# A full-attention layer followed by looped windowed-attention and feed-forward layers

A Trainium2 kernel in raw Bass, and a series of changes to it. Each change is traced through the code, then its result is given.

The kernel runs a full-attention phase over all batches and then a phase that loops over `L` layers of windowed attention, layer norm and a gated feed-forward part. In each phase an `order` text weaves the steps of several batches, and every engine walks that text, running only the steps for which it has a handler. PE multiplies into PSUM slots, ACT takes exponentials and copies, DVE reduces and normalises, Pool does elementwise sums and masking, and SP issues the DMAs. Slots are ordered by one `full` and one `free` semaphore each, and SBUF buffers by named signals whose `at` and `before` counts are computed from the batch number. In the layers phase `l1` finds row maxima with queries on partitions, `l2` recomputes the scores with keys on partitions and subtracts those maxima, and `pv` multiplies the exponentials in four rotating `Pl` tiles with the values.

## The inputs

The reference program's inputs, by name, type and shape:

~~~text
L0_attn_x: float32 [16, 512, 256]
L0_attn_w_qkv: float32 [768, 256]
L0_attn_w_out: float32 [256, 256]
L0_ffn_wqkv: float32 [2, 256, 1536]
L0_ffn_q_scale: float32 [2, 64]
L0_ffn_k_scale: float32 [2, 64]
L0_ffn_wo: float32 [2, 512, 256]
L0_ffn_ln_g: float32 [2, 256]
L0_ffn_ln_b: float32 [2, 256]
L0_ffn_w1: float32 [2, 256, 1364]
L0_ffn_b1: float32 [2, 1364]
L0_ffn_w2: float32 [2, 682, 256]
L0_ffn_b2: float32 [2, 256]
~~~

## The kernel

This version passes the check below. Parts that the changes do not touch are left out, as marked.

~~~python
from contextlib import ExitStack
import numpy as np
import concourse.bass as bass
from concourse import mybir
ALU = mybir.AluOpType
ACT = mybir.ActivationFunctionType
AX = mybir.AxisListType
F32, F16, BF16, I32 = mybir.dt.float32, mybir.dt.float16, mybir.dt.bfloat16, mybir.dt.int32
P = 128
WSCALE = 1024.0
KBOOST = 32.0
EPS = 1e-5
NORM_MIN = 1e-12
MASKED = -1e30
MAGIC = float(0x5F3759DF)
class Signal:
    def __init__(self, sem, name, per):
        self.sem, self.name, self.per, self.seen = sem, name, per, {}
    def up(self, I, n=1):
        self.seen[I.id] = self.seen.get(I.id, 0) + n
        return self.sem, n
    def at(self, I, n):
        return self.sem, I.b * self.per + (n + 1)
    def now(self, I):
        return self.at(I, self.seen[I.id])
    def before(self, I, k):
        return self.sem, (I.b - (k - 1)) * self.per + 1
class Inst:
    def __init__(self, id, par, add, first=False):
        self.id, self.par, self.add, self.first, self.b = id, par, add, first, None
class Section:
    def __init__(self, name, steps, loop=None):
        self.name, self.steps, self.loop = name, steps, loop
# ... lines 34 to 73 left out
class Phase:
    def __init__(self, nc, ctx, name, counts, pools, sections, tiles_of, outer=1, slow={}):
# ... lines 76 to 80 left out
        self.full = {s: ctx.enter_context(nc.semaphore(f"{name}_full_{s}")) for s in slots}
        self.free = {s: ctx.enter_context(nc.semaphore(f"{name}_free_{s}")) for s in slots}
    def new_signal(self, name):
        s = Signal(self.ctx.enter_context(self.nc.semaphore(f"{self.name}_{name}")), name,
# ... lines 85 to 104 left out
class Walk:
    def __init__(self, phase, eng, batches_per_outer=0):
        self.ph, self.eng, self.bpo = phase, eng, batches_per_outer
    def run(self, steps, layer=None):
        for sec in self.ph.sections:
            if sec.loop:
                with self.eng.Fori(sec.loop[0], sec.loop[1]) as i:
                    self.body(sec, steps, i, layer)
            else:
                self.body(sec, steps, None, layer)
# ... lines 115 to 136 left out
    def is_free(self, *key):
        s, _, frees, _ = self.ph.plan.tile[(self.sec.name, self.I.id) + key]
        return At((self.ph.free[s], self._count(s, frees, 1) + 1), frees)
    def is_drained(self, *key):
        s, _, frees, n_free = self.ph.plan.tile[(self.sec.name, self.I.id) + key]
        return At((self.ph.free[s], self._count(s, frees + n_free, 1) + 1), frees + n_free)
    def wait(self, a, b):
        if a[0] is b[0]:
            self.eng.wait_ge(*max(a, b, key=lambda at: at.count))
        else:
            self.eng.wait_ge(*a)
            self.eng.wait_ge(*b)
    def fills(self, *key):
        return self.ph.full[self.slot(*key)], 1
    def frees(self, *key):
        return self.ph.free[self.slot(*key)], 1
    def slot(self, *key):
        return self.ph.plan.tile[(self.sec.name, self.I.id) + key][0]
def rsqrt(dve, link, v, y, t):
    link(dve.tensor_scalar(t.bitcast(I32), v.bitcast(I32), 1, None, ALU.logical_shift_right))
    link(dve.tensor_scalar(y.bitcast(I32), t.bitcast(I32), -1.0, MAGIC, ALU.mult, ALU.add))
# ... lines 158 to 184 left out
def stop(sp, at, held):
    sp.wait_ge(*at)
    sp.sem_inc(held, 1)
def identities(pool, done, mats):
# ... lines 189 to 191 left out
    for m in mats:
        pool.affine_select(out=m[:], in_=m[:], compare_op=ALU.not_equal, fill=1.0, base=0,
                           pattern=[[-1, P]], channel_multiplier=1).then_inc(done, 1)
def full_attention_phase(nc, counts, x, w_qkv, w_out, out, attn_res):
    B, T, D = x.shape
    NT, NC = T // P, D // P
    H = 16
    DH = D // H
    HG = 4
    NG = H // HG
    VW = P // HG
    SW = 4 * DH + 2
    cos, sin = rope_tables(T, DH)
    cos_d = nc.inline_tensor(cos, name="rope_cos").ap()
    sin_d = nc.inline_tensor(sin, name="rope_sin").ap()
    last = B - 1
    order = """T.M2,3,0 T.M2,3,1 T.MV,3,0 B.M1,0 B.M1,1 T.MV,3,1 T.M2,3,2 B.M1,2 T.MV,3,2 T.M2,3,3 B.M1,3 T.MV,3,3
               B.M1,4 B.MM,0 T.MO,3 B.M1,5 T.MT B.M1,6 T.MP A.LX
               B.M2,0,0 B.M1,7 B.M2,0,1 B.MV,0,0 B.M1,8 B.MM,1 B.M2,0,2 B.MV,0,1 A.LN,0 B.M2,0,3 B.MV,0,2 B.M1,9 A.LN,1
               B.MV,0,3 B.M2,1,0 B.M1,10 A.LN,2 A.LS B.MO,0 B.M2,1,1 B.MV,1,0 A.XT
               B.M1,11 B.M2,1,2 B.MV,1,1 B.MM,2 B.M1,12 A.MQ,0 B.M2,1,3 B.MV,1,2 B.M1,13 A.MQ,1 B.MV,1,3 A.SS,0 B.M1,14 B.MO,1
               B.M2,2,0 A.MS,0 A.SS,1 B.M2,2,1 B.MV,2,0 B.M1,15 A.MQ,2 A.MS,1 B.M2,2,2 B.MV,2,1 A.SS,2 A.MQ,3 B.MM,3
               B.M2,2,3 B.MV,2,2 A.MS,2 A.SS,3 B.MV,2,3 B.MO,2 A.MS,3"""
    def a(name, par, add, first=False):
        return Inst(name, par, add, first)
    sections = [
        Section("start", woven(order, A=a("A_0", 0, lambda i: 0, True))),
        Section("first", woven(order, B=a("B_0", 0, lambda i: 0), A=a("A_1", 1, lambda i: 1))
                + woven(order, B=a("B_1", 1, lambda i: 1), T=a("T_0", 0, lambda i: 0), A=a("A_2", 0, lambda i: 2))),
        Section("pairs", woven(order, B=a("B_even", 0, lambda i: i * 2), T=a("T_odd", 1, lambda i: i * 2 - 1),
                               A=a("A_odd", 1, lambda i: i * 2 + 1))
                + woven(order, B=a("B_odd", 1, lambda i: i * 2 + 1), T=a("T_even", 0, lambda i: i * 2),
                        A=a("A_even", 0, lambda i: i * 2 + 2)), loop=(1, B // 2 - 1)),
        Section("end", woven(order, B=a("B_14", 0, lambda i: last - 1), T=a("T_13", 1, lambda i: last - 2),
                             A=a("A_15", 1, lambda i: last))
# ... lines 227 to 244 left out
    with ExitStack() as ctx:
        def sb(name, shape, dt):
            return ctx.enter_context(nc.sbuf_tensor("m_" + name, shape, dt))
        ph = Phase(nc, ctx, "m", counts, pools, sections, tiles_of)
        psum = {s: ctx.enter_context(nc.psum_tensor("m_" + s, [P, 1024], F32)) for s in pools["pair"]}
        psum |= {s: ctx.enter_context(nc.psum_tensor("m_" + s, [P, 512], F32)) for s in pools["acc"]}
# ... lines 251 to 261 left out
        QT, KT = [[sb(f"{n}{p}", [P, H, T], F16) for p in range(2)] for n in ("QT", "KT")]
# ... lines 263 to 265 left out
        OT = [sb(f"OT{r}", [P, T], F32) for r in range(2)]
# ... lines 267 to 281 left out
        w_loaded, zeroed = [ctx.enter_context(nc.semaphore("m_" + n)) for n in ("w_loaded", "zeroed")]
        w_hi, const_done = [ctx.enter_context(nc.semaphore("m_" + n)) for n in ("w_hi", "const_done")]
        sp_held = ctx.enter_context(nc.semaphore("m_sp_held"))
        w_lo, ident_done = [ctx.enter_context(nc.semaphore("m_" + n)) for n in ("w_lo", "ident_done")]
# ... lines 286 to 378 left out
        def _(act):
            w = Walk(ph, act)
            act.wait_ge(w_loaded, 16)
            act.activation(wq_h[:], stage_q, ACT.Copy, scale=WSCALE).then_inc(w_hi, 1)
            act.wait_ge(w_loaded, 32)
            act.activation(wo_h[:], stage_o, ACT.Copy, scale=WSCALE).then_inc(w_hi, 1)
            act.wait_ge(const_done, 6)
            act.wait_ge(zeroed, 5)
            def xt(I):
                act.wait_ge(*w.is_full("XT"))
                act.activation(xT_h[:].rearrange("p c t -> p (c t)"), psum[w.slot("XT")][:, :], ACT.Copy)\
                    .then_inc(*xT_h_ready.up(I))
            def mq(I, t):
                act.wait_ge(*w.is_full("MQ", t))
                act.activation(vm[I.par][:, t, :, 0:DH],
                               psum[w.slot("MQ", t)][:, 2 * D:3 * D].rearrange("p (h d) -> p h d", h=H),
                               ACT.Copy, scale=1 / WSCALE).then_inc(*w.frees("MQ", t))
            def ms(I, t):
                act.wait_ge(*w.is_full("MSk", t))
                act.activation(KT[I.par][0:4 * DH + 1, :, t * P:(t + 1) * P],
                               psum[w.slot("MSk", t)][:, :].bitcast(F16)[0:4 * DH + 1, :].rearrange("p (h t) -> p h t", h=H),
                               ACT.Copy).then_inc(*w.frees("MSk", t))
                if t == NT - 1:
                    act.activation(mark_a[:], mark_in[:], ACT.Copy).then_inc(*kv_ready.up(I))
            def mmax(I, g):
                act.wait_ge(*w.is_full("MM", g))
                act.wait_ge(*mrow_done.at(I, 16 * g))
                act.activation(mT[:], psum[w.slot("MM", g)][:, :].bitcast(F16)[0:HG, 0:T], ACT.Copy)\
                    .then_inc(*w.frees("MM", g))
            def m2(I, g, kt):
                n = g * NT + kt
                if n >= 2 and (n - 2) % NT < NT - 1:
                    g2, kt2 = divmod(n - 2, NT)
                    if g2 == NG - 1:
                        act.wait_ge(*pv_last.at(I, kt2 + 1))
                    else:
                        act.wait_ge(*pv_done.at(I, g2 * (NT - 1) + kt2 + 1))
                for u in range(HG // 2):
                    act.wait_ge(*w.is_full("M2", g, kt, u))
                    act.activation(Pr[kt % 2][:, 2 * u:2 * u + 2, :].rearrange("p h t -> p (h t)"),
                                   psum[w.slot("M2", g, kt, u)][:, :], ACT.Exp)\
                        .then_inc(*w.frees("M2", g, kt, u))
            def mv_(I, g, kt):
                if kt < NT - 1:
                    return
                act.wait_ge(*w.is_full("MV", g))
                act.activation(OT[g % 2][:], psum[w.slot("MV", g)][:, :], ACT.Copy)\
                    .then_inc(*w.frees("MV", g))
            def mt(I):
                act.wait_ge(*w.is_full("MT"))
                act.activation(oT_h[:].rearrange("p c t -> p (c t)"), psum[w.slot("MT")][:, :], ACT.Copy)\
                    .then_inc(*oT_h_ready.up(I))
            w.run({"XT": xt, "MQ": mq, "MS": ms, "MM": mmax, "M2": m2, "MV": mv_, "MT": mt})
# ... lines 432 to 450 left out
            def ln(I, part):
                def link(ins):
                    ins.then_inc(*ln_link.up(I))
                    dve.wait_ge(*ln_link.now(I))
                (ln_statistics, ln_rsqrt, ln_apply)[part](I, link)
# ... lines 456 to 494 left out
                def part(st, i):
                    return st[r][:, :, i * DH:(i + 1) * DH]
                src = rc[r][:].rearrange("p (i h d) -> p i h d", i=2, h=H)
                def two(st, i, step):
                    return st[r][:, :, 0:4 * DH].rearrange("p h (s d) -> p h s d", s=4)[:, :, i:i + step + 1:step, :]
# ... lines 500 to 543 left out
        def _(pool):
            w = Walk(ph, pool)
            identities(pool, ident_done, (ident, identf))
            def mq(I, t):
                pool.wait_ge(*w.is_drained("MQ", t))
                pool.tensor_tensor(rc[t % 2][:], rc[t % 2][:], rs[t % 2][:], ALU.add).then_inc(*summed.up(I))
            w.run({"MQ": mq})
        @block.sync
        def _(sp):
            hold = lambda at: stop(sp, at, sp_held)
            w = Walk(ph, sp)
            ph.start_credits(sp)
            sp.dma_start(stage_q, w_qkv.rearrange("(c p) n -> p c n", p=P)).then_inc(w_loaded, 16)
            sp.wait_ge(w_loaded, 16)
            sp.dma_start(stage_o, w_out.rearrange("(c p) n -> p c n", p=P)).then_inc(w_loaded, 16)
            sp.wait_ge(w_loaded, 32)
            sp.dma_start(cos_t[:], cos_d.rearrange("(t p) i d -> p t i d", p=P)).then_inc(w_loaded, 16)
            sp.dma_start(sin_t[:], sin_d.rearrange("(t p) i d -> p t i d", p=P)).then_inc(w_loaded, 16)
            def lx(I):
                if I.id not in ("A_0", "A_1"):
                    hold(res_ready.before(I, 2))
                sp.dma_start(xin[I.par][:], x_v[I.b]).then_inc(*x_loaded.up(I, 16))
            def ls(I):
                hold(xn_ready.at(I, NT))
                sp.dma_start(out_v[I.b], xn[:]).then_inc(*xn_stored.up(I, 16))
            def mmax(I, g):
                hold(w.is_drained("MM", g))
                sp.dma_start(QT[I.par][4 * DH:4 * DH + 1, g * HG:(g + 1) * HG, :], mT[:]).then_inc(*mrow_done.up(I, 16))
            def mp(I):
                hold(w.is_drained("MP"))
                sp.dma_start(res_v[I.b], res[:]).then_inc(*res_stored.up(I, 16))
            w.run({"LX": lx, "LS": ls, "MM": mmax, "MP": mp})
            end = Inst("after", 0, None)
            end.b = B
            hold(xn_stored.at(end, 0))
            hold(res_stored.at(end, 0))
    return ph.measured()
def layers_phase(nc, counts, wqkv, q_scale, k_scale, wo, ln_g, ln_b, w1, b1, w2, b2, out, attn_res):
    B, T, D = out.shape
    L = wqkv.shape[0]
    NT, NC = T // P, D // P
    W = P
    INNER = wo.shape[1]
    H = 8
    DH = INNER // H
    NP_ = H // 2
    HID = w2.shape[1]
    NF = -(-HID // P)
    TAIL = HID - (NF - 1) * P
    NK = 2 * (NT - 1) * W + W
    base_cos, base_sin = xpos_tables(T, DH, W, 8.0)
    cos_d = nc.inline_tensor(base_cos, name="xpos_cos").ap()
    sin_d = nc.inline_tensor(base_sin, name="xpos_sin").ap()
    last_only = np.zeros((L, 1), np.float32)
    last_only[L - 1] = 1.0
    last_only_d = nc.inline_tensor(last_only, name="last_only").ap()
    RS = 13
    order = """A.XT F.W1,0 A.QK,0 F.W1,1 F.H1,0 A.XR N.LX A.SQ,0 A.QK,1 A.HI,0 F.H1,1 F.W1,2 A.SH,0
               A.SQ,1 A.QK,2 A.HI,1 A.ST,0 F.H1,2 F.W1,3 A.SH,1 A.SQ,2 A.QK,3 A.HI,2 A.ST,1 F.H1,3 F.W1,4 A.SH,2 F.W1,5
               F.W2,0 A.HI,3 A.SQ,3 A.SH,3 F.W2,1 A.ST,2 A.ST,3 F.H1,4 F.H1,5
               A.L1,0 A.L1,1 A.L1,2 A.L1,3 A.L1,4 A.L1,5 A.L1,6 A.L1,7 F.W2,2 A.LM N.LN
               A.L2,0 A.L2,1 A.L2,2 A.L2,3 A.PV,0 A.L2,4 A.RD,0 N.LS A.L2,5 A.PV,1 A.RX,0 A.L2,6 A.RD,1 A.OL,0 N.ZB A.L2,7
               A.PV,2 A.RX,1 A.RD,2 A.OL,1 A.PV,3 N.XH A.RX,2 A.WO,0 A.RD,3 A.OL,2 A.WO,1 A.RX,3 A.WO,2 A.OL,3 A.WO,3"""
    a = lambda n, add: Inst(n, 0, add)
    prep = a("prep", lambda i: 0)
    sections = [
        Section("weights", [("WB", prep)]),
        Section("first", woven(order, A=a("A_first", lambda i: 0))),
        Section("second", woven(order, A=a("A_second", lambda i: 1), N=a("N_second", lambda i: 0))),
# ... lines 613 to 635 left out
    with ExitStack() as ctx:
        def sb(name, shape, dt):
            return ctx.enter_context(nc.sbuf_tensor("f_" + name, shape, dt))
        ph = Phase(nc, ctx, "f", counts, pools, sections, tiles_of, outer=L, slow={"QK": 2.5})
        psum = {s: ctx.enter_context(nc.psum_tensor("f_" + s, [P, 1024], F32)) for s in pools["pair"]}
# ... lines 641 to 659 left out
        QT, KH, KL = qkt[:, 0], qkt[:, 1], qkt[:, 2]
# ... lines 661 to 665 left out
        X = [sb(f"X{r}", [P, NT, 2, DH], F32) for r in range(2)]
# ... lines 667 to 671 left out
        xh = sb("xh", [P, NT, D], F32)
        xhT_h, xhT_l = sb("xhT_h", [P, NC, T], F16), sb("xhT_l", [P, NC, T], F16)
        G, hp_ = [[sb(f"{n}{r}", [P, T], F32) for r in range(2)] for n in ("G", "hp")]
        hT_h, hT_l = sb("hT_h", [P, NF, T], F16), sb("hT_l", [P, NF, T], F16)
        ar, xr = sb("ar", [P, NT, D], F32), sb("xr", [P, NT, D], F32)
        mark_v, mark_p = sb("mark_v", [1, 1], F32), sb("mark_p", [1, 1], F32)
        mark_l = sb("mark_l", [1, H], F32)
        mark_x, mark_h = sb("mark_x", [1, 1], F32), sb("mark_h", [1, 1], F32)
        flat = qkt[:].rearrange("p a h t -> p (a h t)").bitcast(F32)
        n_q = NC * 3 * INNER
        st_q = flat[:, 0:n_q].rearrange("p (c n) -> p c n", c=NC)
        st_1 = flat[:, n_q:n_q + NC * 2 * HID].rearrange("p (c n) -> p c n", c=NC)
        st_2 = hT_h[:].rearrange("p f t -> p (f t)").bitcast(F32).rearrange("p (f n) -> p f n", f=NF)
        st_o = u[0][:].rearrange("p (f n) -> p f n", f=NP_)
        S = ph.new_signal
        w_loaded, w_hi, w_lo, w1_scaled, tables_done = S("w_loaded"), S("w_hi"), S("w_lo"), S("w1_scaled"), S("tables_done")
        x_loaded, xT_h_ready, sq_ready, q_link = S("x_loaded"), S("xT_h_ready"), S("sq_ready"), S("q_link")
        bt_used, u_ready, hi_ready, lo_link, stack_ready = S("bt_used"), S("u_ready"), S("hi_ready"), S("lo_link"), S("stack_ready")
        den_link, x_ready, oT_h_ready, oT_l_ready = S("den_link"), S("x_ready"), S("oT_h_ready"), S("oT_l_ready")
        x1_ready, shifted, ar_loaded, xb_ready, z_ready = S("x1_ready"), S("shifted"), S("ar_loaded"), S("xb_ready"), S("z_ready")
        ln_link, xh_ready, xhT_h_ready = S("ln_link"), S("xh_ready"), S("xhT_h_ready")
        g_ready, hh_ready, hl_ready, y_stored = S("g_ready"), S("hh_ready"), S("hl_ready"), S("y_stored")
        q_lo_ready, hs_ready, masked = S("q_lo_ready"), S("hs_ready"), S("masked")
        xT_ready, xhT_ready, xr_loaded = S("xT_ready"), S("xhT_ready"), S("xr_loaded")
        sp_held = ctx.enter_context(nc.semaphore("f_sp_held"))
        const_done, mask_zero, mask_done = [ctx.enter_context(nc.semaphore("f_" + n)) for n in ("const_done", "mask_zero", "mask_done")]
        N_CONST, N_MASK = 7, 9
        out_v = out.rearrange("b (t p) d -> b p t d", p=P)
        res_v = attn_res.rearrange("b (t p) d -> b p t d", p=P)
        block = ctx.enter_context(nc.Block())
        def layer_inst(layer):
            I = Inst("layer", 0, None)
            I.b = layer
            return I
        def rows(f):
            return P if f < NF - 1 else TAIL
        def hidden(g, f):
            return slice(g * HID + f * P, g * HID + f * P + rows(f))
        @block.tensor
        def _(pe):
# ... lines 712 to 714 left out
            def weight_bias(I):
                K = layer_inst(w.layer)
                pe.wait_ge(*w_loaded.at(K, w_loaded.per))
                pe.wait_ge(*w.is_free("WB"))
                for g in range(2):
                    for f in range(NF):
                        for c in range(NC):
                            mm = pe.matmul(psum[w.slot("WB")][0:rows(f), g * NF + f:g * NF + f + 1],
                                           st_1[:, c, hidden(g, f)], lnb[:, c:c + 1], start=(c == 0), stop=(c == NC - 1))
                mm.then_inc(*w.fills("WB"))
                pe.wait_ge(*w_lo.at(K, 4))
                pe.wait_ge(*tables_done.at(K, 4))
            def to_columns(key, src, ready):
                pe.wait_ge(*ready)
                pe.wait_ge(*w.is_free(key))
                for c in range(NC):
                    for t in range(NT):
                        mm = pe.transpose(psum[w.slot(key)][:, c * T + t * P:c * T + (t + 1) * P],
                                          src[:, t, c * P:(c + 1) * P], identf[:])
                mm.then_inc(*w.fills(key))
            def xt(I):
                to_columns("XT", xs, x_loaded.at(I, 16))
            def qk(I, t):
                pe.wait_ge(*xT_ready.at(I, 1))
                for key, cols in (("QK", (0, INNER)), ("V", (2 * INNER,))):
                    pe.wait_ge(*w.is_free(key, t))
                    for i, n0 in enumerate(cols):
                        for c in range(NC):
# ... lines 743 to 747 left out
            def st(I, t):
                r = t % 2
                for key, ready, parts in (("STa", q_lo_ready, (qst, khh)), ("STb", stack_ready, (kll,))):
                    pe.wait_ge(*ready.at(I, t + 1))
                    pe.wait_ge(*w.is_free(key, t))
                    ps = psum[w.slot(key, t)][:, :].bitcast(F16)
                    for i, m in enumerate(parts):
# ... lines 755 to 757 left out
            def l1(I, h):
                w.wait(w.is_drained("STa", NT - 1), w.is_free("L1", h))
                ps = psum[w.slot("L1", h)]
                for n in range(NT):
# ... lines 762 to 764 left out
                    mm = pe.matmul(ps[:, (2 * n + lo) * W:2 * (n + 1) * W], QT[:, h, n * W:(n + 1) * W],
                                   KH[:, h, (n - 1 + lo) * W:(n + 1) * W], start=False, stop=True, skip_group_check=True)
                mm.then_inc(*w.fills("L1", h))
            def lm(I):
                w.wait(w.is_drained("L1", H - 1), w.is_free("LM"))
                ps = psum[w.slot("LM")][:, :].bitcast(BF16)
                for t in range(NT):
                    mm = pe.transpose(ps[0:H, t * P:(t + 1) * P], negm[:, t, :], identb[:])
                mm.then_inc(*w.fills("LM"))
            def l2(I, h):
                w.wait(w.is_drained("LM"), w.is_free("L2", h))
                ps = psum[w.slot("L2", h)]
                for j in range(NT):
                    n = min(2 * W, T - j * W)
                    dst = ps[:, 2 * j * W:2 * j * W + n]
                    q = slice(j * W, j * W + n)
                    pe.matmul(dst, sel[:, h, :], mT[:, q], start=True, stop=False, skip_group_check=True)
                    pe.matmul(dst, KH[:, h, j * W:(j + 1) * W], QT[:, h, q], start=False, stop=False, skip_group_check=True)
                    mm = pe.matmul(dst, KL[:, h, j * W:(j + 1) * W], QT[:, h, q], start=False, stop=True, skip_group_check=True)
                mm.then_inc(*w.fills("L2", h))
            def pv(I, hp):
                pe.wait_ge(*masked.at(I, 2 * (2 * hp + 2)))
                pe.wait_ge(*w.is_free("PV", hp))
                ps = psum[w.slot("PV", hp)]
                for j in range(NT):
                    n = min(2 * W, T - j * W)
                    for i in range(2):
                        h = 2 * hp + i
                        pe.matmul(ps[i * DH:(i + 1) * DH, j * W:j * W + n], vl[:, j, h * DH:(h + 1) * DH],
                                  Pl[h % 4][:, 2 * j * W:2 * j * W + n], start=(j == 0), stop=(j == NT - 1), skip_group_check=True)
                for i in range(2):
                    pe.matmul(ps[i * DH + 32:i * DH + 64, T:T + W], zeros[:, 0:32], zeros[:, :], start=True, stop=False,
                              skip_group_check=True)
                for j0 in range(0, NT, 2):
                    for i in range(2):
                        for j in (j0, j0 + 1):
                            n = min(2 * W, T - j * W)
                            r0 = i * DH + 32 * (j % 2)
                            mm = pe.matmul(ps[r0:r0 + 32, T + j * W:T + j * W + n], ones[:],
                                           Pl[(2 * hp + i) % 4][:, 2 * j * W:2 * j * W + n], start=(j == 0), stop=(j >= NT - 2),
                                           skip_group_check=True)
                mm.then_inc(*w.fills("PV", hp))
            def rd(I, hp):
                w.wait(w.is_drained("PV", hp), w.is_free("RD", hp))
                for t in range(NT):
                    mm = pe.transpose(psum[w.slot("RD", hp)][:, t * P:(t + 1) * P], od[hp % 2][:, 1, t * P:(t + 1) * P], identf[:])
                mm.then_inc(*w.fills("RD", hp))
            def rx(I, hp):
                pe.wait_ge(*x_ready.at(I, hp + 1))
                pe.wait_ge(*w.is_free("RX", hp))
                for t in range(NT):
                    mm = pe.transpose(psum[w.slot("RX", hp)][:, t * P:(t + 1) * P],
                                      X[hp % 2][:, t].rearrange("p i d -> p (i d)"), identf[:])
                mm.then_inc(*w.fills("RX", hp))
            def to_rows(key, tiles, cs, n_k, parts, w_h, w_l):
                for t in tiles:
# ... lines 821 to 826 left out
            def wo_(I, c):
                pe.wait_ge(*oT_l_ready.at(I, c + 1))
                if c == 0:
                    pe.wait_ge(*w.is_free("WO"))
                mm = to_rows("WO", range(NT), (c,), NP_, (oT_h, oT_l), wo_h, wo_l)
                if c == NP_ - 1:
                    mm.then_inc(*w.fills("WO"))
            def xh_(I):
                to_columns("XH", xh, xh_ready.at(I, 1))
            def w1_(I, f):
                pe.wait_ge(*xhT_ready.at(I, 1))
                pe.wait_ge(*w.is_free("W1", f))
                for g in range(2):
                    for c in range(NC):
                        for k, (a_, b_) in enumerate(((w1_h, xhT_h), (w1_l, xhT_h), (w1_h, xhT_l))):
                            mm = pe.matmul(psum[w.slot("W1", f)][0:rows(f), g * T:(g + 1) * T], a_[:, c, hidden(g, f)], b_[:, c, :],
                                           start=(c == 0 and k == 0), stop=(c == NC - 1 and k == 2))
                mm.then_inc(*w.fills("W1", f))
            def w2_(I, part):
                if part == 0:
                    pe.wait_ge(*w.is_free("W2"))
# ... lines 848 to 855 left out
        def _(act):
            w = Walk(ph, act, B)
            act.wait_ge(const_done, N_CONST)
            def weight_hi(I):
                K = layer_inst(w.layer)
# ... lines 861 to 899 left out
            def l2(I, h):
                act.wait_ge(*w.is_full("L2", h))
                act.activation(Pl[h % 4][:], psum[w.slot("L2", h)][:, 0:NK], ACT.Exp, scale=1 / KBOOST).then_inc(*w.frees("L2", h))
            def pv(I, hp):
                act.wait_ge(*w.is_full("PV", hp))
                act.activation(od[hp % 2][:].rearrange("p a t -> p (a t)"), psum[w.slot("PV", hp)][:, :], ACT.Copy)\
                    .then_inc(*w.frees("PV", hp))
# ... lines 907 to 927 left out
        def _(dve):
# ... lines 929 to 940 left out
            def weights(I):
                K = layer_inst(w.layer)
# ... lines 943 to 978 left out
            def qk(I, t):
                def link(ins):
                    ins.then_inc(*q_link.up(I))
                    dve.wait_ge(*q_link.now(I))
                ps = psum[w.slot("QK", t)]
                dve.wait_ge(*sq_ready.at(I, t + 1))
                link(dve.tensor_reduce(ss[:], sq[:].rearrange("p (h d) -> p h d", d=DH), AX.X, ALU.add))
                link(dve.tensor_scalar(ss[:], ss[:], (NORM_MIN * WSCALE) ** 2, None, ALU.max))
                if t >= 2:
                    dve.wait_ge(*q_lo_ready.at(I, t - 1))
                dve.tensor_tensor(u[t % 2][:].rearrange("p (i h d) -> p i h d", i=2, h=H),
                                  ps[:, :].rearrange("p (i h d) -> p i h d", i=2, h=H),
# ... lines 991 to 993 left out
                for i in range(2):
                    ins = dve.tensor_tensor(
# ... lines 996 to 998 left out
                        ALU.mult)
                ins.then_inc(*w.frees("QK", t))
                if t > 0:
                    dve.wait_ge(*u_ready.at(I, t))
                rsqrt(dve, link, ss[:], rn[:], rt[:])
            def sh(I, t):
# ... lines 1005 to 1007 left out
                dve.tensor_tensor(kll[r][:, :, 0:DH], src[:, 1], khh[r][:, :, 0:DH], ALU.subtract).then_inc(*lo_link.up(I))
                dve.wait_ge(*lo_link.now(I))
                dve.tensor_copy(kll[r][:, :, DH:2 * DH], kll[r][:, :, 0:DH]).then_inc(*stack_ready.up(I))
            def l1(I, h):
                dve.wait_ge(*w.is_full("L1", h))
                dve.tensor_reduce(negm[:, :, h], psum[w.slot("L1", h)][:, :].rearrange("p (n k) -> p n k", n=NT),
                                  AX.X, ALU.max, negate=True).then_inc(*w.frees("L1", h))
            def rd(I, hp):
                dve.wait_ge(*w.is_full("RD", hp))
                dve.tensor_reduce(den[:], psum[w.slot("RD", hp)][:, 0:T].rearrange("p (t i e r) -> p t i e r", t=NT, i=2, e=2)[:, :, :, :, 0],
                                  AX.X, ALU.add).then_inc(*w.frees("RD", hp))
                dve.wait_ge(*w.is_drained("RD", hp))
                dve.reciprocal(rden[:], den[:]).then_inc(*den_link.up(I))
                dve.wait_ge(*den_link.now(I))
                dve.tensor_copy(X[hp % 2][:], rden[:].unsqueeze(3).to_broadcast([P, NT, 2, DH])).then_inc(*x_ready.up(I))
            def rx(I, hp):
                dve.wait_ge(*w.is_full("RX", hp))
                dve.tensor_tensor(o[hp % 2][:], psum[w.slot("RX", hp)][:, 0:T], od[hp % 2][:, 0, :], ALU.mult)\
                    .then_inc(*w.frees("RX", hp))
            def ol(I, hp):
                dve.wait_ge(*oT_h_ready.at(I, hp + 1))
                dve.tensor_tensor(oT_l[:, hp, :], o[hp % 2][:], oT_h[:, hp, :], ALU.subtract).then_inc(*oT_l_ready.up(I))
            def wo_(I, c):
                if c < NP_ - 1:
                    return
                dve.wait_ge(*w.is_full("WO"))
                dve.wait_ge(*xr_loaded.at(I, 16))
                dve.wait_ge(*shifted.before(I, 1))
                dve.wait_ge(*xb_ready.before(I, 1))
                dve.scalar_tensor_tensor(x1[:].rearrange("p t d -> p (t d)"), psum[w.slot("WO")][:, :], 1 / WSCALE,
                                         xr[:].rearrange("p t d -> p (t d)"), ALU.mult, ALU.add).then_inc(*w.frees("WO"))
                dve.memset(mark_v[:], 0.0).then_inc(*x1_ready.up(I))
            def zb(I):
                dve.wait_ge(*xb_ready.at(I, 1))
                dve.wait_ge(*ar_loaded.at(I, 16))
                dve.scalar_tensor_tensor(xb[:].rearrange("p t d -> p (t d)"), ar[:].rearrange("p t d -> p (t d)"), is_last[:, 0:1],
                                         xb[:].rearrange("p t d -> p (t d)"), ALU.mult, ALU.add).then_inc(*z_ready.up(I))
            def ln(I):
                def link(ins):
                    ins.then_inc(*ln_link.up(I))
                    dve.wait_ge(*ln_link.now(I))
                dve.wait_ge(*shifted.at(I, 32))
                for t in range(NT):
                    dve.bn_stats(stats[:, t, 0, :], x1[:, t, 0:D // 2])
                    ins = dve.bn_stats(stats[:, t, 1, :], x1s[:, t, :])
                link(ins)
                dve.memset(mark_v[:], 0.0)
                for t in range(NT):
                    ins = dve.bn_aggr(mv[:, t, :], stats[:, t].rearrange("p a s -> p (a s)"))
                link(ins)
                link(dve.tensor_scalar(var[:], mv[:, :, 1], EPS, None, ALU.add))
                rsqrt(dve, link, var[:], rstd[:], tmp[:])
                for t in range(NT):
                    for i, src in enumerate((x1[:, t, 0:D // 2], x1s[:, t, :])):
                        ins = dve.tensor_scalar(xh[:, t, i * (D // 2):(i + 1) * (D // 2)], src, mv[:, t, 0:1], rstd[:, t:t + 1],
                                                ALU.subtract, ALU.mult)
                ins.then_inc(*xh_ready.up(I))
            def xh_(I):
                dve.wait_ge(*xhT_h_ready.at(I, 1))
                dve.tensor_tensor(xhT_l[:].rearrange("p c t -> p (c t)"), psum[w.slot("XH")][:, :],
                                  xhT_h[:].rearrange("p c t -> p (c t)"), ALU.subtract).then_inc(*w.frees("XH"))
                dve.memset(mark_h[:], 0.0).then_inc(*xhT_ready.up(I))
            def w1_(I, f):
                n = rows(f)
                if f >= 2:
                    dve.wait_ge(*hl_ready.at(I, f - 1))
                dve.wait_ge(*g_ready.at(I, f + 1))
                dve.scalar_tensor_tensor(hp_[f % 2][0:n, :], psum[w.slot("W1", f)][0:n, 0:T], bias[0:n, 0, f:f + 1],
                                         G[f % 2][0:n, :], ALU.add, ALU.mult).then_inc(*w.frees("W1", f))
            def w2_(I, part):
                if part < 2:
                    return
                dve.wait_ge(*w.is_full("W2"))
                dve.wait_ge(*z_ready.at(I, 1))
                dve.scalar_tensor_tensor(xb[:].rearrange("p t d -> p (t d)"), psum[w.slot("W2")][:, :], 1 / WSCALE,
                                         xb[:].rearrange("p t d -> p (t d)"), ALU.mult, ALU.add).then_inc(*w.frees("W2"))
            with dve.Fori(0, L) as layer:
                w.run({"WB": weights, "XT": xt, "QK": qk, "SH": sh, "L1": l1, "RD": rd, "RX": rx, "OL": ol, "WO": wo_,
                       "LN": ln, "ZB": zb, "XH": xh_, "W1": w1_, "W2": w2_}, layer)
        @block.gpsimd
        def _(pool):
            w = Walk(ph, pool, B)
            mats = (ident, identb, identf, sel, masks, mask0)
            for m in mats:
                pool.memset(m[:], 0.0).then_inc(mask_zero, 1)
            pool.wait_ge(mask_zero, len(mats))
            for m in (ident, identb, identf):
                pool.affine_select(out=m[:], in_=m[:], compare_op=ALU.not_equal, fill=1.0, base=0,
                                   pattern=[[-1, P]], channel_multiplier=1).then_inc(mask_done, 1)
            pool.affine_select(out=sel[:], in_=sel[:], compare_op=ALU.not_equal, fill=1.0, base=0,
                               pattern=[[-1, H], [0, P]], channel_multiplier=1).then_inc(mask_done, 1)
            pool.affine_select(out=masks[:, 0, :], in_=masks[:, 0, :], compare_op=ALU.is_ge, fill=MASKED, base=0,
                               pattern=[[1, P]], channel_multiplier=-1).then_inc(mask_done, 1)
            pool.memset(mask0[:, 0, :], MASKED).then_inc(mask_done, 1)
            for m in (masks, mask0):
                pool.affine_select(out=m[:, 1, :], in_=m[:, 1, :], compare_op=ALU.is_ge, fill=MASKED, base=0,
                                   pattern=[[-1, P]], channel_multiplier=1).then_inc(mask_done, 1)
            pool.memset(mark_p[:], 0.0).then_inc(mask_done, 1)
            def qk(I, t):
                r = t % 2
                pool.wait_ge(*w.is_drained("QK", t))
                pool.tensor_tensor(u[r][:], u[r][:], bt[:], ALU.add).then_inc(*bt_used.up(I))
                pool.wait_ge(*bt_used.now(I))
                pool.wait_ge(*q_link.at(I, RS * (t + 1)))
                pool.tensor_tensor(u[r][:].rearrange("p (h d) -> p h d", d=DH), u[r][:].rearrange("p (h d) -> p h d", d=DH),
                                   rn[:].unsqueeze(2).to_broadcast([P, 2 * H, DH]), ALU.mult).then_inc(*u_ready.up(I))
            def sq_(I, t):
                r = t % 2
                pool.wait_ge(*hi_ready.at(I, t + 1))
                pool.tensor_tensor(qst[r][:, :, DH:2 * DH], u[r][:, 0:INNER].rearrange("p (h d) -> p h d", h=H),
                                   qst[r][:, :, 0:DH], ALU.subtract).then_inc(*q_lo_ready.up(I))
            def h1(I, f):
                n = rows(f)
                pool.wait_ge(*hs_ready.at(I, f + 1))
                pool.tensor_tensor(hT_l[0:n, f, :], hp_[f % 2][0:n, :], hT_h[0:n, f, :], ALU.subtract).then_inc(*hl_ready.up(I))
            def l2(I, h):
                pool.wait_ge(*w.is_drained("L2", h))
                pool.tensor_tensor(mark_l[:, h:h + 1], mark_p[:], mark_p[:], ALU.add)
                own = Pl[h % 4][:].rearrange("p (j k) -> p j k", k=W)[:, 0:2 * NT - 1:2, :]
                nxt = Pl[h % 4][:].rearrange("p (j k) -> p j k", k=W)[:, 1:2 * NT - 1:2, :]
                pool.affine_select(out=own, in_=own, compare_op=ALU.is_ge, fill=0.0, base=0,
                                   pattern=[[0, NT], [1, W]], channel_multiplier=-1).then_inc(*masked.up(I))
                pool.affine_select(out=nxt, in_=nxt, compare_op=ALU.is_ge, fill=0.0, base=0,
                                   pattern=[[0, NT - 1], [-1, W]], channel_multiplier=1).then_inc(*masked.up(I))
            def ls(I):
                pool.wait_ge(*x1_ready.at(I, 1))
                pool.wait_ge(*y_stored.at(I, 0))
                pool.tensor_tensor(xb[:], x1[:], b2_t[:].unsqueeze(1).to_broadcast([P, NT, D]), ALU.add).then_inc(*xb_ready.up(I))
            with pool.Fori(0, L) as layer:
                w.run({"QK": qk, "SQ": sq_, "H1": h1, "L2": l2, "LS": ls}, layer)
        @block.sync
        def _(sp):
            hold = lambda at: stop(sp, at, sp_held)
            w = Walk(ph, sp, B)
            ph.start_credits(sp)
            def weights(I):
                K = layer_inst(w.layer)
                layer = w.layer
                done = Inst("layer_before", 0, None)
                done.b = layer * B
                hold(y_stored.at(done, 0))
                sp.wait_ge(const_done, N_CONST)
                def load(dst, src):
                    sp.dma_start(dst, src, allow_slow_non_contiguous=True).then_inc(*w_loaded.up(K, 16))
                for c in range(NC):
                    load(st_1[:, c, :], w1[layer][c * P:(c + 1) * P, :])
                load(lnb[:], ln_b[layer].rearrange("(c p) -> p c", p=P))
                load(lng[:], ln_g[layer].rearrange("(c p) -> p c", p=P))
                for g in range(2):
                    load(b1_t[:, g, 0:NF - 1], b1[layer][g * HID:g * HID + (NF - 1) * P].rearrange("(f p) -> p f", p=P))
                    load(b1_t[0:TAIL, g, NF - 1:NF], b1[layer][g * HID + (NF - 1) * P:(g + 1) * HID].rearrange("(p o) -> p o", o=1))
                load(st_q, wqkv[layer].rearrange("(c p) n -> p c n", p=P))
                load(st_o, wo[layer].rearrange("(c p) n -> p c n", p=P))
                load(st_2[:, 0:NF - 1, :], w2[layer][0:(NF - 1) * P, :].rearrange("(f p) n -> p f n", p=P))
                load(st_2[0:TAIL, NF - 1, :], w2[layer][(NF - 1) * P:HID, :])
                load(cos_t[:], cos_d.rearrange("(t p) i d -> p t i d", p=P))
                load(sin_t[:], sin_d.rearrange("(t p) i d -> p t i d", p=P))
                load(qk_scale[:, 0, :], q_scale[layer].partition_broadcast(P))
                load(qk_scale[:, 1, :], k_scale[layer].partition_broadcast(P))
                load(b2_t[:], b2[layer].partition_broadcast(P))
                load(is_last[:], last_only_d[layer].partition_broadcast(P))
            def xt(I):
                hold(xT_ready.before(I, 1))
                sp.dma_start(xs[:], out_v[I.local]).then_inc(*x_loaded.up(I, 16))
            def xr_(I):
                hold(x1_ready.before(I, 1))
                sp.dma_start(xr[:], out_v[I.local]).then_inc(*xr_loaded.up(I, 16))
            def lx(I):
                hold(x1_ready.at(I, 1))
                hold(xh_ready.before(I, 1))
                sp.dma_start(x1s[1:P, :, :], x1[0:P - 1, :, D // 2:D]).then_inc(*shifted.up(I, 16))
                sp.dma_start(x1s[0:1, 1:NT, :], x1[P - 1:P, 0:NT - 1, D // 2:D]).then_inc(*shifted.up(I, 16))
                hold(z_ready.before(I, 1))
                sp.dma_start(ar[:], res_v[I.local]).then_inc(*ar_loaded.up(I, 16))
            def w2_(I, part):
                if part < 2:
                    return
                hold(w.is_drained("W2"))
                sp.dma_start(out_v[I.local], xb[:]).then_inc(*y_stored.up(I, 16))
            with sp.Fori(0, L) as layer:
                w.run({"WB": weights, "XT": xt, "XR": xr_, "LX": lx, "W2": w2_}, layer)
            end = Inst("after", 0, None)
            end.b = L * B
            hold(y_stored.at(end, 0))
    return ph.measured()
def program(nc, counts, x, w_qkv, w_out, wqkv, q_scale, k_scale, wo, ln_g, ln_b, w1, b1, w2, b2, out):
    attn_res = nc.dram_tensor("attn_res", x.shape, F32, kind="Internal").ap()
    found = full_attention_phase(nc, counts, x, w_qkv, w_out, out, attn_res)
    return found | layers_phase(nc, counts, wqkv, q_scale, k_scale, wo, ln_g, ln_b, w1, b1, w2, b2, out, attn_res)
_INS = ["L0_attn_x", "L0_attn_w_qkv", "L0_attn_w_out", "L0_ffn_wqkv", "L0_ffn_q_scale", "L0_ffn_k_scale", "L0_ffn_wo",
        "L0_ffn_ln_g", "L0_ffn_ln_b", "L0_ffn_w1", "L0_ffn_b1", "L0_ffn_w2", "L0_ffn_b2"]
_TRANSPOSED = ("L0_attn_w_qkv", "L0_attn_w_out")
def kernel(**inputs):
# ... lines 1201 to 1203 left out
    def build(counts):
        nc = bacc.Bacc("TRN2", target_bir_lowering=False, num_devices=1)
        args = [nc.dram_tensor("in_" + n, arrays[n].shape, mybir.dt.from_np(arrays[n].dtype), kind="ExternalInput").ap()
                for n in _INS]
        out = nc.dram_tensor("out", arrays["L0_attn_x"].shape, F32, kind="ExternalOutput").ap()
# ... lines 1209 to 1214 left out
~~~

## The check

Each version is built for the chip and then run in the instruction-level simulator with its race detector on. The run must end, and the outputs must be finite and agree with the reference within bounds. A version can fail by a data race (a PSUM bank conflict among them), a semaphore race, a deadlock, NaN or inf, wrong values, a read of memory that it has not written, or a refusal by the build. The simulator fills memory that was never written with NaN and refuses most reads of bytes that still belong to an earlier tile.

## Change 1, to the kernel above

~~~diff
--- before.py
+++ after.py
@@ -675,7 +675,7 @@
         hT_h, hT_l = sb("hT_h", [P, NF, T], F16), sb("hT_l", [P, NF, T], F16)
         ar, xr = sb("ar", [P, NT, D], F32), sb("xr", [P, NT, D], F32)
         mark_v, mark_p = sb("mark_v", [1, 1], F32), sb("mark_p", [1, 1], F32)
-        mark_l = sb("mark_l", [1, H], F32)
+        mark_l = sb("mark_l", [1, 1], F32)
         mark_x, mark_h = sb("mark_x", [1, 1], F32), sb("mark_h", [1, 1], F32)
         flat = qkt[:].rearrange("p a h t -> p (a h t)").bitcast(F32)
         n_q = NC * 3 * INNER
@@ -1122,7 +1122,7 @@
                 pool.tensor_tensor(hT_l[0:n, f, :], hp_[f % 2][0:n, :], hT_h[0:n, f, :], ALU.subtract).then_inc(*hl_ready.up(I))
             def l2(I, h):
                 pool.wait_ge(*w.is_drained("L2", h))
-                pool.tensor_tensor(mark_l[:, h:h + 1], mark_p[:], mark_p[:], ALU.add)
+                pool.tensor_tensor(mark_l[:], mark_p[:], mark_p[:], ALU.add)
                 own = Pl[h % 4][:].rearrange("p (j k) -> p j k", k=W)[:, 0:2 * NT - 1:2, :]
                 nxt = Pl[h % 4][:].rearrange("p (j k) -> p j k", k=W)[:, 1:2 * NT - 1:2, :]
                 pool.affine_select(out=own, in_=own, compare_op=ALU.is_ge, fill=0.0, base=0,
~~~

The scratch buffer `mark_l` shrinks from `[1, H]` to `[1, 1]`, and the Pool `l2` writes the same single element for every head instead of one column per head. Two things are to be checked: whether successive `tensor_tensor` writes to `mark_l` are ordered against each other by a wait, and whether no other code depends on a separate `mark_l` column per head.

For each head Pool issues `pool.wait_ge(*w.is_drained("L2", h))`, the `tensor_tensor` into `mark_l` and two `affine_select` calls. Only the selects carry an increment, on `masked`, and Pool never waits for it. The order runs `A.L2,0 A.L2,1 A.L2,2 A.L2,3 A.PV,0`, so Pool has no other step between heads 0 and 1.

Head 1's wait counts the free by ACT's exponential of head 1. That exponential waits for PE's `l2`, which waits for `LM` and a free slot; PE first asks for `masked`, at 4, in `pv(0)`. Nothing in head 1's wait therefore follows from head 0's Pool work. The Trainium skill's "GPSIMD Engine Reference" says that consecutive Pool instructions are no barrier between Q7 cores, and the race detector asks for a wait: both now write the same element, and no wait orders the second write against the first.

`mark_l` appears only in its allocation and this write, so no code needs a column per head. Both writes store 0.0 and nothing reads them, so a chip would not be harmed; the race detector still refuses the pair.

Verdict: it fails with a data race.

Result: the version failed with a data race.

~~~text
RaceCondition: Single-core race (core 0)
WRITE(f_mark_l) without proper synchronization with prior op WRITE(f_mark_l) which is Pool instruction #101, but this WRITE is only synchronized with Pool instructions through #100.
Prior Instruction I-12508 :  PL TensorTensor wait:S[f_free_p2]>=R[Pool_tmp_12505] out=[dt.float32@f_mark_l_set:[[1, 1], [1, 1]]] in=[dt.float32@f_mark_p_set:[[1, 1], [1, 1]], dt.float32@f_mark_p_set:[[1, 1], [1, 1]]] op=AluOpType.add 
Current Instruction I-12514 :  PL TensorTensor wait:S[f_free_p1]>=R[Pool_tmp_12511] out=[dt.float32@f_mark_l_set:[[1, 1], [1, 1]]] in=[dt.float32@f_mark_p_set:[[1, 1], [1, 1]], dt.float32@f_mark_p_set:[[1, 1], [1, 1]]] op=AluOpType.add 
~~~

## Change 2, to the kernel above

~~~diff
--- before.py
+++ after.py
@@ -774,11 +774,13 @@
             def l2(I, h):
                 w.wait(w.is_drained("LM"), w.is_free("L2", h))
                 ps = psum[w.slot("L2", h)]
+                mk = masks[:].rearrange("p a k -> p (a k)")
                 for j in range(NT):
                     n = min(2 * W, T - j * W)
                     dst = ps[:, 2 * j * W:2 * j * W + n]
                     q = slice(j * W, j * W + n)
-                    pe.matmul(dst, sel[:, h, :], mT[:, q], start=True, stop=False, skip_group_check=True)
+                    pe.matmul(dst, identb[:], mk[:, 0:n], start=True, stop=False, skip_group_check=True)
+                    pe.matmul(dst, sel[:, h, :], mT[:, q], start=False, stop=False, skip_group_check=True)
                     pe.matmul(dst, KH[:, h, j * W:(j + 1) * W], QT[:, h, q], start=False, stop=False, skip_group_check=True)
                     mm = pe.matmul(dst, KL[:, h, j * W:(j + 1) * W], QT[:, h, q], start=False, stop=True, skip_group_check=True)
                 mm.then_inc(*w.fills("L2", h))
~~~

In the tensor engine's `l2`, a matmul of `identb` with `masks` now opens each accumulation, and the `sel` matmul adds to it instead of starting it. Two things are to be checked: whether `masks`, with keys on partitions and queries on columns, masks the same entries as Pool's `affine_select` calls, and whether every later matmul into `dst` accumulates on the columns that `start=True` opened.

In `l2` the stationary operand is a key block of `KH` and the moving one is `QT`, so partitions are keys of block `j` and columns are queries of blocks `j` and `j + 1`. `masks[:, 0, :]` is built with `pattern=[[1, P]]` and `channel_multiplier=-1`: 0 where query ≥ key, `MASKED` elsewhere, the test of the select on `own`. `masks[:, 1, :]` keeps key ≥ query, the test on `nxt`. `identb` copies these rows, and the exponential of −1e30/32 is 0, the value the selects write. Pool built `masks` before its first `sq_`, whose `q_lo_ready` PE awaits in `st` ahead of `l2`; each Q7 core finishes its share of one instruction before it starts the next, and `sq_` completes only when all eight cores have.

All four matmuls name one `dst` of 128 partitions and `n` columns, 256 or, for `j = 3`, 128; `mk[:, 0:n]` has that width. The first sets the written bits there, so the other three add. Blocks 0 and 1 share a bank, as do 2 and 3. By the Trainium skill's "PSUM — Partial Sum Buffer" a starting matmul clears the bank's bits but not its data, and the earlier block's chain has ended by then.

Verdict: it passes the check.

Result: the version passed the check.

## Change 3, on top of change 2

This one passes the check and is taken as given; later changes start from it.

~~~diff
--- before.py
+++ after.py
@@ -207,10 +207,11 @@
     last = B - 1
     order = """T.M2,3,0 T.M2,3,1 T.MV,3,0 B.M1,0 B.M1,1 T.MV,3,1 T.M2,3,2 B.M1,2 T.MV,3,2 T.M2,3,3 B.M1,3 T.MV,3,3
                B.M1,4 B.MM,0 T.MO,3 B.M1,5 T.MT B.M1,6 T.MP A.LX
-               B.M2,0,0 B.M1,7 B.M2,0,1 B.MV,0,0 B.M1,8 B.MM,1 B.M2,0,2 B.MV,0,1 A.LN,0 B.M2,0,3 B.MV,0,2 B.M1,9 A.LN,1
-               B.MV,0,3 B.M2,1,0 B.M1,10 A.LN,2 A.LS B.MO,0 B.M2,1,1 B.MV,1,0 A.XT
-               B.M1,11 B.M2,1,2 B.MV,1,1 B.MM,2 B.M1,12 A.MQ,0 B.M2,1,3 B.MV,1,2 B.M1,13 A.MQ,1 B.MV,1,3 A.SS,0 B.M1,14 B.MO,1
-               B.M2,2,0 A.MS,0 A.SS,1 B.M2,2,1 B.MV,2,0 B.M1,15 A.MQ,2 A.MS,1 B.M2,2,2 B.MV,2,1 A.SS,2 A.MQ,3 B.MM,3
+               B.M2,0,0 B.M1,7 B.M2,0,1 B.MV,0,0 A.LN,0 B.M1,8 B.MM,1 B.M2,0,2 B.MV,0,1 A.LN,1 B.M2,0,3
+               B.MV,0,2 B.M1,9 A.LN,2 B.MV,0,3 A.LS B.M2,1,0 B.M1,10 B.MO,0 A.XT
+               B.M2,1,1 B.MV,1,0 B.M1,11 B.M2,1,2 A.MQ,0 B.MV,1,1 B.MM,2 B.M1,12 B.M2,1,3 B.MV,1,2
+               A.MQ,1 A.SS,0 B.M1,13 B.MV,1,3 B.M1,14 B.MO,1
+               B.M2,2,0 A.MS,0 A.SS,1 B.M1,15 B.M2,2,1 A.MQ,2 B.MV,2,0 A.MS,1 B.MM,3 B.M2,2,2 A.SS,2 B.MV,2,1 A.MQ,3
                B.M2,2,3 B.MV,2,2 A.MS,2 A.SS,3 B.MV,2,3 B.MO,2 A.MS,3"""
     def a(name, par, add, first=False):
         return Inst(name, par, add, first)
@@ -691,7 +692,7 @@
         x1_ready, shifted, ar_loaded, xb_ready, z_ready = S("x1_ready"), S("shifted"), S("ar_loaded"), S("xb_ready"), S("z_ready")
         ln_link, xh_ready, xhT_h_ready = S("ln_link"), S("xh_ready"), S("xhT_h_ready")
         g_ready, hh_ready, hl_ready, y_stored = S("g_ready"), S("hh_ready"), S("hl_ready"), S("y_stored")
-        q_lo_ready, hs_ready, masked = S("q_lo_ready"), S("hs_ready"), S("masked")
+        q_lo_ready, hs_ready = S("q_lo_ready"), S("hs_ready")
         xT_ready, xhT_ready, xr_loaded = S("xT_ready"), S("xhT_ready"), S("xr_loaded")
         sp_held = ctx.enter_context(nc.semaphore("f_sp_held"))
         const_done, mask_zero, mask_done = [ctx.enter_context(nc.semaphore("f_" + n)) for n in ("const_done", "mask_zero", "mask_done")]
@@ -785,8 +786,7 @@
                     mm = pe.matmul(dst, KL[:, h, j * W:(j + 1) * W], QT[:, h, q], start=False, stop=True, skip_group_check=True)
                 mm.then_inc(*w.fills("L2", h))
             def pv(I, hp):
-                pe.wait_ge(*masked.at(I, 2 * (2 * hp + 2)))
-                pe.wait_ge(*w.is_free("PV", hp))
+                w.wait(w.is_drained("L2", 2 * hp + 1), w.is_free("PV", hp))
                 ps = psum[w.slot("PV", hp)]
                 for j in range(NT):
                     n = min(2 * W, T - j * W)
@@ -1039,15 +1039,14 @@
                 dve.scalar_tensor_tensor(x1[:].rearrange("p t d -> p (t d)"), psum[w.slot("WO")][:, :], 1 / WSCALE,
                                          xr[:].rearrange("p t d -> p (t d)"), ALU.mult, ALU.add).then_inc(*w.frees("WO"))
                 dve.memset(mark_v[:], 0.0).then_inc(*x1_ready.up(I))
-            def zb(I):
+            def ln(I):
+                def link(ins):
+                    ins.then_inc(*ln_link.up(I))
+                    dve.wait_ge(*ln_link.now(I))
                 dve.wait_ge(*xb_ready.at(I, 1))
                 dve.wait_ge(*ar_loaded.at(I, 16))
                 dve.scalar_tensor_tensor(xb[:].rearrange("p t d -> p (t d)"), ar[:].rearrange("p t d -> p (t d)"), is_last[:, 0:1],
                                          xb[:].rearrange("p t d -> p (t d)"), ALU.mult, ALU.add).then_inc(*z_ready.up(I))
-            def ln(I):
-                def link(ins):
-                    ins.then_inc(*ln_link.up(I))
-                    dve.wait_ge(*ln_link.now(I))
                 dve.wait_ge(*shifted.at(I, 32))
                 for t in range(NT):
                     dve.bn_stats(stats[:, t, 0, :], x1[:, t, 0:D // 2])
@@ -1085,7 +1084,7 @@
                                          xb[:].rearrange("p t d -> p (t d)"), ALU.mult, ALU.add).then_inc(*w.frees("W2"))
             with dve.Fori(0, L) as layer:
                 w.run({"WB": weights, "XT": xt, "QK": qk, "SH": sh, "L1": l1, "RD": rd, "RX": rx, "OL": ol, "WO": wo_,
-                       "LN": ln, "ZB": zb, "XH": xh_, "W1": w1_, "W2": w2_}, layer)
+                       "LN": ln, "XH": xh_, "W1": w1_, "W2": w2_}, layer)
         @block.gpsimd
         def _(pool):
             w = Walk(ph, pool, B)
@@ -1122,21 +1121,12 @@
                 n = rows(f)
                 pool.wait_ge(*hs_ready.at(I, f + 1))
                 pool.tensor_tensor(hT_l[0:n, f, :], hp_[f % 2][0:n, :], hT_h[0:n, f, :], ALU.subtract).then_inc(*hl_ready.up(I))
-            def l2(I, h):
-                pool.wait_ge(*w.is_drained("L2", h))
-                pool.tensor_tensor(mark_l[:, h:h + 1], mark_p[:], mark_p[:], ALU.add)
-                own = Pl[h % 4][:].rearrange("p (j k) -> p j k", k=W)[:, 0:2 * NT - 1:2, :]
-                nxt = Pl[h % 4][:].rearrange("p (j k) -> p j k", k=W)[:, 1:2 * NT - 1:2, :]
-                pool.affine_select(out=own, in_=own, compare_op=ALU.is_ge, fill=0.0, base=0,
-                                   pattern=[[0, NT], [1, W]], channel_multiplier=-1).then_inc(*masked.up(I))
-                pool.affine_select(out=nxt, in_=nxt, compare_op=ALU.is_ge, fill=0.0, base=0,
-                                   pattern=[[0, NT - 1], [-1, W]], channel_multiplier=1).then_inc(*masked.up(I))
             def ls(I):
                 pool.wait_ge(*x1_ready.at(I, 1))
                 pool.wait_ge(*y_stored.at(I, 0))
                 pool.tensor_tensor(xb[:], x1[:], b2_t[:].unsqueeze(1).to_broadcast([P, NT, D]), ALU.add).then_inc(*xb_ready.up(I))
             with pool.Fori(0, L) as layer:
-                w.run({"QK": qk, "SQ": sq_, "H1": h1, "L2": l2, "LS": ls}, layer)
+                w.run({"QK": qk, "SQ": sq_, "H1": h1, "LS": ls}, layer)
         @block.sync
         def _(sp):
             hold = lambda at: stop(sp, at, sp_held)
@@ -1174,7 +1164,7 @@
             def xr_(I):
                 hold(x1_ready.before(I, 1))
                 sp.dma_start(xr[:], out_v[I.local]).then_inc(*xr_loaded.up(I, 16))
-            def lx(I):
+            def ls(I):
                 hold(x1_ready.at(I, 1))
                 hold(xh_ready.before(I, 1))
                 sp.dma_start(x1s[1:P, :, :], x1[0:P - 1, :, D // 2:D]).then_inc(*shifted.up(I, 16))
@@ -1187,7 +1177,7 @@
                 hold(w.is_drained("W2"))
                 sp.dma_start(out_v[I.local], xb[:]).then_inc(*y_stored.up(I, 16))
             with sp.Fori(0, L) as layer:
-                w.run({"WB": weights, "XT": xt, "XR": xr_, "LX": lx, "W2": w2_}, layer)
+                w.run({"WB": weights, "XT": xt, "XR": xr_, "LS": ls, "W2": w2_}, layer)
             end = Inst("after", 0, None)
             end.b = L * B
             hold(y_stored.at(end, 0))
~~~

## Change 4, on top of change 3

~~~diff
--- before.py
+++ after.py
@@ -599,12 +599,12 @@
     last_only[L - 1] = 1.0
     last_only_d = nc.inline_tensor(last_only, name="last_only").ap()
     RS = 13
-    order = """A.XT F.W1,0 A.QK,0 F.W1,1 F.H1,0 A.XR N.LX A.SQ,0 A.QK,1 A.HI,0 F.H1,1 F.W1,2 A.SH,0
-               A.SQ,1 A.QK,2 A.HI,1 A.ST,0 F.H1,2 F.W1,3 A.SH,1 A.SQ,2 A.QK,3 A.HI,2 A.ST,1 F.H1,3 F.W1,4 A.SH,2 F.W1,5
-               F.W2,0 A.HI,3 A.SQ,3 A.SH,3 F.W2,1 A.ST,2 A.ST,3 F.H1,4 F.H1,5
-               A.L1,0 A.L1,1 A.L1,2 A.L1,3 A.L1,4 A.L1,5 A.L1,6 A.L1,7 F.W2,2 A.LM N.LN
-               A.L2,0 A.L2,1 A.L2,2 A.L2,3 A.PV,0 A.L2,4 A.RD,0 N.LS A.L2,5 A.PV,1 A.RX,0 A.L2,6 A.RD,1 A.OL,0 N.ZB A.L2,7
-               A.PV,2 A.RX,1 A.RD,2 A.OL,1 A.PV,3 N.XH A.RX,2 A.WO,0 A.RD,3 A.OL,2 A.WO,1 A.RX,3 A.WO,2 A.OL,3 A.WO,3"""
+    order = """A.XT F.W1,0 F.W1,1 F.H1,0 A.QK,0 F.W1,2 F.H1,1 A.XR A.SQ,0 A.QK,1 A.HI,0 F.W1,3 F.H1,2 A.SH,0
+               A.SQ,1 A.QK,2 A.HI,1 A.ST,0 F.H1,3 F.W1,4 A.SH,1 A.SQ,2 A.QK,3 A.HI,2 A.ST,1 F.W1,5 A.SH,2
+               F.H1,4 F.W2,0 F.H1,5 F.W2,1 A.HI,3 A.SQ,3 A.SH,3 A.ST,2 A.ST,3
+               A.L1,0 A.L1,1 A.L1,2 A.L1,3 F.W2,2 A.L1,4 A.L1,5 A.L1,6 A.L1,7 A.LM N.LS A.L2,0 A.L2,1
+               A.L2,2 A.PV,0 A.L2,3 A.RD,0 A.L2,4 A.PV,1 A.RX,0 A.L2,5 A.RD,1 A.OL,0 N.LN A.L2,6 A.PV,2 A.RX,1 A.L2,7
+               A.RD,2 A.OL,1 A.PV,3 A.RX,2 A.WO,0 A.RD,3 A.OL,2 N.XH A.WO,1 A.RX,3 A.WO,2 A.OL,3 A.WO,3"""
     a = lambda n, add: Inst(n, 0, add)
     prep = a("prep", lambda i: 0)
     sections = [
@@ -676,7 +676,6 @@
         hT_h, hT_l = sb("hT_h", [P, NF, T], F16), sb("hT_l", [P, NF, T], F16)
         ar, xr = sb("ar", [P, NT, D], F32), sb("xr", [P, NT, D], F32)
         mark_v, mark_p = sb("mark_v", [1, 1], F32), sb("mark_p", [1, 1], F32)
-        mark_l = sb("mark_l", [1, H], F32)
         mark_x, mark_h = sb("mark_x", [1, 1], F32), sb("mark_h", [1, 1], F32)
         flat = qkt[:].rearrange("p a h t -> p (a h t)").bitcast(F32)
         n_q = NC * 3 * INNER
~~~

The layers phase gets a new step order, with `N.LS` ahead of `N.LN` and without `N.LX` and `N.ZB`, and the unused `mark_l` is removed. Two things are to be checked: whether each `Pl[h % 4]` is read by its `pv` before the exponential of head `h + 4` overwrites it, and whether the waits of `ls`, `ln`, `xh_` and `w2_` can all be met in the new order.

`pv(hp)` reads `Pl[(2 * hp + i) % 4]`, and ACT's exponential of head `h` writes `Pl[h % 4]` once `is_full("L2", h)` holds. PE now runs `A.PV,0` before `A.L2,4` and `A.L2,5`, and `A.PV,1` before `A.L2,6` and `A.L2,7`. Matmuls complete in program order, so the fill of head `h + 4` means that head `h` has been read. `A.PV,0` to `A.PV,3` follow `A.L2,1`, `A.L2,3`, `A.L2,5` and `A.L2,7`, so each `is_drained("L2", 2 * hp + 1)` can be met.

`F.W2,2` precedes `N.LS`. Its DVE `w2_` needs `z_ready` from an earlier `ln`, and SP's store then gives Pool's `ls` its `y_stored`. SP's `ls` holds on `x1_ready` from an earlier `wo_`, and on `xh_ready` and `z_ready` of the batch before. `N.LN` follows `N.LS`, so the DMAs and the sum behind `shifted`, `ar_loaded` and `xb_ready` stand ahead of `ln`. `N.XH` follows `N.LN`, which gives it `xh_ready`. Each `F.W1` from 2 on still follows the `F.H1` two before it, whose `hl_ready` DVE's `w1_` awaits. In the layers phase no handler is bound to `LX` or `ZB`, and no line uses `mark_l`.

Verdict: it passes the check.

Result: the version passed the check.

## Change 5, on top of change 3

~~~diff
--- before.py
+++ after.py
@@ -599,12 +599,12 @@
     last_only[L - 1] = 1.0
     last_only_d = nc.inline_tensor(last_only, name="last_only").ap()
     RS = 13
-    order = """A.XT F.W1,0 A.QK,0 F.W1,1 F.H1,0 A.XR N.LX A.SQ,0 A.QK,1 A.HI,0 F.H1,1 F.W1,2 A.SH,0
-               A.SQ,1 A.QK,2 A.HI,1 A.ST,0 F.H1,2 F.W1,3 A.SH,1 A.SQ,2 A.QK,3 A.HI,2 A.ST,1 F.H1,3 F.W1,4 A.SH,2 F.W1,5
-               F.W2,0 A.HI,3 A.SQ,3 A.SH,3 F.W2,1 A.ST,2 A.ST,3 F.H1,4 F.H1,5
-               A.L1,0 A.L1,1 A.L1,2 A.L1,3 A.L1,4 A.L1,5 A.L1,6 A.L1,7 F.W2,2 A.LM N.LN
-               A.L2,0 A.L2,1 A.L2,2 A.L2,3 A.PV,0 A.L2,4 A.RD,0 N.LS A.L2,5 A.PV,1 A.RX,0 A.L2,6 A.RD,1 A.OL,0 N.ZB A.L2,7
-               A.PV,2 A.RX,1 A.RD,2 A.OL,1 A.PV,3 N.XH A.RX,2 A.WO,0 A.RD,3 A.OL,2 A.WO,1 A.RX,3 A.WO,2 A.OL,3 A.WO,3"""
+    order = """A.XT F.W1,0 F.W1,1 F.H1,0 A.QK,0 F.W1,2 F.H1,1 A.XR A.SQ,0 A.QK,1 A.HI,0 F.W1,3 F.H1,2 A.SH,0
+               A.SQ,1 A.QK,2 A.HI,1 A.ST,0 F.H1,3 F.W1,4 A.SH,1 A.SQ,2 A.QK,3 A.HI,2 A.ST,1 F.W1,5 A.SH,2
+               F.H1,4 F.W2,0 F.H1,5 F.W2,1 A.HI,3 A.SQ,3 A.SH,3 A.ST,2 A.ST,3
+               A.L1,0 A.L1,1 A.L1,2 A.L1,3 F.W2,2 A.L1,4 A.L1,5 A.L1,6 A.L1,7 A.LM N.LS A.L2,0 A.L2,1
+               A.L2,2 A.PV,0 A.L2,3 A.RD,0 A.L2,4 A.PV,1 A.RX,0 A.L2,5 A.RD,1 A.OL,0 N.LN A.L2,6 A.PV,2 A.RX,1 A.L2,7
+               A.RD,2 A.OL,1 A.PV,3 A.RX,2 A.WO,0 A.RD,3 A.OL,2 N.XH A.WO,1 A.RX,3 A.WO,2 A.OL,3 A.WO,3"""
     a = lambda n, add: Inst(n, 0, add)
     prep = a("prep", lambda i: 0)
     sections = [
@@ -676,7 +676,6 @@
         hT_h, hT_l = sb("hT_h", [P, NF, T], F16), sb("hT_l", [P, NF, T], F16)
         ar, xr = sb("ar", [P, NT, D], F32), sb("xr", [P, NT, D], F32)
         mark_v, mark_p = sb("mark_v", [1, 1], F32), sb("mark_p", [1, 1], F32)
-        mark_l = sb("mark_l", [1, H], F32)
         mark_x, mark_h = sb("mark_x", [1, 1], F32), sb("mark_h", [1, 1], F32)
         flat = qkt[:].rearrange("p a h t -> p (a h t)").bitcast(F32)
         n_q = NC * 3 * INNER
@@ -775,13 +774,11 @@
             def l2(I, h):
                 w.wait(w.is_drained("LM"), w.is_free("L2", h))
                 ps = psum[w.slot("L2", h)]
-                mk = masks[:].rearrange("p a k -> p (a k)")
                 for j in range(NT):
                     n = min(2 * W, T - j * W)
                     dst = ps[:, 2 * j * W:2 * j * W + n]
                     q = slice(j * W, j * W + n)
-                    pe.matmul(dst, identb[:], mk[:, 0:n], start=True, stop=False, skip_group_check=True)
-                    pe.matmul(dst, sel[:, h, :], mT[:, q], start=False, stop=False, skip_group_check=True)
+                    pe.matmul(dst, sel[:, h, :], mT[:, q], start=True, stop=False, skip_group_check=True)
                     pe.matmul(dst, KH[:, h, j * W:(j + 1) * W], QT[:, h, q], start=False, stop=False, skip_group_check=True)
                     mm = pe.matmul(dst, KL[:, h, j * W:(j + 1) * W], QT[:, h, q], start=False, stop=True, skip_group_check=True)
                 mm.then_inc(*w.fills("L2", h))
~~~

The layers phase gets a new step order, `mark_l` is removed, and `l2` on the tensor engine drops the `identb`/`masks` matmul, so that the `sel` matmul starts the accumulation again. Two things are to be checked: whether the waits of `ls`, `ln` and `w2_` can all be met in the new order, and whether entries outside the attention window are still zero in `Pl` when `pv` reads it.

`F.W2,2` stands before `N.LS`, and `N.LS` before `N.LN`. DVE's `w2_` needs `z_ready` from an earlier `ln`; SP's store then gives Pool's `ls` its `y_stored`. SP's `ls` holds only on signals of earlier rounds, and `ln` takes `xb_ready`, `ar_loaded` and `shifted` from the step before it. These waits can be met.

`Pl` is written by ACT's `ACT.Exp` alone; Pool's map `{"QK": qk, "SQ": sq_, "H1": h1, "LS": ls}` holds no select. After the diff `dst` sums only `sel` with `mT`, `KH` and `KL`. In each of the seven 128 by 128 halves, 8128 entries outside the window are pulled down by nothing. `mT` does not bound them: `masks` and `mask0`, whose first half is all `MASKED`, are laid out for `l1`, so its maxima cover the window only.

The exponential therefore gets positive arguments, `pv` mixes those keys in, and `Fori(0, L)` feeds the stored result to the next layer. With no ceiling, the exponential over the `L2` slot can leave the finite range. The outputs would be wrong too, but they are compared only after the run.

Verdict: it produces NaN or inf.

Result: the version produced NaN or inf.

~~~text
NonfiniteError: dt.float32@f_p2_set:[[1024, 128], [1, 896]]_acted has 1 nonfinite elements, 0.0008719308035714285%
~~~
